# A change to a kernel

A Trainium2 kernel in raw Bass. Each change is traced through the code before it is run; then its result is given, and at the end why.

## The inputs

The reference program's inputs, by name, type and shape:

~~~text
x: float32 [6250, 64]
src: int32 [206250]
dst: int32 [206250]
edge_attr_16: float32 [206250, 16]
edge_attr_64: float32 [206250, 64]
L0_gnn_W_edge: float32 [64, 16]
L0_gnn_b_edge: float32 [64]
L0_gnn_W1: float32 [64, 64]
L0_gnn_b1: float32 [64]
L0_gnn_gamma: float32 [64]
L0_gnn_beta: float32 [64]
L0_gnn_W2: float32 [64, 64]
L0_gnn_b2: float32 [64]
L1_gnn_M_W: float32 [64, 128]
L1_gnn_M_b: float32 [64]
L1_gnn_U_W: float32 [64, 128]
L1_gnn_U_b: float32 [64]
~~~

## The kernel

This version passes the check below.

~~~python
from contextlib import ExitStack
import numpy as np
import concourse.bass as bass
from concourse import mybir
F32 = mybir.dt.float32
I32 = mybir.dt.int32
ALU = mybir.AluOpType
ACT = mybir.ActivationFunctionType
AX_X = mybir.AxisListType.X
N = 6250
D = 64
EDGES = 206250
EDGE_DIM = (16, 64)
NODE_P = 125
NODE_COLS = N // NODE_P
P = 128
BATCH = 13
TILES = 1612
BATCHES = TILES // BATCH
PAIRS = BATCHES // 2
WINDOW = 64
PASSES = -(-N // WINDOW)
ACC_COLS = N + WINDOW + 6
GROUP = 8
GROUPS = [(j, min(GROUP, NODE_COLS - j)) for j in range(0, NODE_COLS, GROUP)]
NG = len(GROUPS)
COL_PAIRS = NODE_COLS // 2
START_GROUP = 4
START_GROUPS = [(q, min(START_GROUP, COL_PAIRS - q), h) for q in range(0, COL_PAIRS, START_GROUP) for h in range(2)]
STAT_CHUNK = 500
STAT_CHUNKS = [(c, min(STAT_CHUNK, N - c)) for c in range(0, N, STAT_CHUNK)]
LN_EPS = 1e-5
BN_EPS = 1e-5
assert NODE_P * NODE_COLS == N and TILES * P >= EDGES and BATCHES * BATCH == TILES and BATCHES % 2 == 0
assert BATCHES <= P
PARAMS = {}
PARAM_COLS = 0
for _name, _width in (("identity", P), ("iota", WINDOW), ("ones", P), ("w_edge", D), ("b_edge", D), ("b2", D), ("m_b", D), ("w1", D),
                      ("w2", D), ("m_node", D), ("m_edge", D), ("u_node", D), ("u_sum", D),
                      ("b1", 1), ("u_b", 1), ("gamma", 1), ("beta", 1), ("eps", 1)):
    PARAMS[_name] = slice(PARAM_COLS, PARAM_COLS + _width)
    PARAM_COLS += _width
class EdgeSems:
    def __init__(self, sem, layer):
        def pair(what):
            return [sem(f"{what}_l{layer}_s{s}") for s in range(2)]
        self.idx_ready = pair("idx_ready")
        self.gathers_begun = sem(f"gathers_begun_l{layer}")
        self.weighting_begun = sem(f"weighting_begun_l{layer}")
        self.pass_begun = sem(f"pass_begun_l{layer}")
        self.rows_landed = pair("rows_landed")
        self.attr_landed = pair("attr_landed")
        self.projected = pair("projected")
        self.added = pair("added")
        self.relu_done = pair("relu_done")
        self.onehot_done = pair("onehot_done")
        self.scattered = pair("scattered")
        self.window_copied = pair("window_copied")
        self.weighted = pair("weighted")
        self.accumulated = pair("accumulated")
def done(k):
    return k + 2
def freed(k):
    return k + 1
def build(nc, x, idx, dst, attr0, attr1, params, out):
    attrs = (attr0, attr1)
    table = [nc.dram_tensor(f"node_table_l{layer}", (N, D), F32, kind="Internal").ap() for layer in range(2)]
    with ExitStack() as ctx:
        def sb(name, shape, dt=F32):
            return ctx.enter_context(nc.sbuf_tensor(name, shape, dt))
        def ps(name, shape):
            return ctx.enter_context(nc.psum_tensor(name, shape, F32))
        def sem(name):
            return ctx.enter_context(nc.semaphore(name))
        par = sb("par", [P, PARAM_COLS])
        idx_all = sb("idx_all", [P, TILES + 2 * BATCH], I32)
        dst_int = sb("dst_int", [P, TILES], I32)
        rel = sb("rel", [P, TILES])
        idx_slot = sb("idx_slot", [P, 2, BATCH], I32)
        rows = sb("rows", [P, 2, BATCH * D])
        attr_buf = sb("attr_buf", [D, 2, BATCH * P])
        pre = sb("pre", [P, 2, BATCH * D])
        msg = sb("msg", [P, 2, BATCH * D])
        onehot = sb("onehot", [P, 2, BATCH, WINDOW])
        window = sb("window", [D, 2, WINDOW])
        acc = sb("acc", [D, ACC_COLS])
        zh = sb("zh", [D, NODE_COLS, NODE_P])
        hT = sb("hT", [2 * D, COL_PAIRS, NODE_P])
        xs = sb("xs", [NODE_P, NODE_COLS, D])
        xc = sb("xc", [NODE_P, NODE_COLS, D])
        sq = sb("sq", [NODE_P, NODE_COLS, D])
        ln_sum = sb("ln_sum", [NODE_P, NODE_COLS])
        ln_mean = sb("ln_mean", [NODE_P, NODE_COLS])
        ln_var = sb("ln_var", [NODE_P, NODE_COLS])
        ln_std = sb("ln_std", [NODE_P, NODE_COLS])
        ln_inv = sb("ln_inv", [NODE_P, NODE_COLS])
        ext = sb("ext", [P, 2, BATCHES])
        lohi = sb("lohi", [P, 4])
        base_row = sb("base_row", [1, BATCHES])
        base_int = sb("base_int", [1, BATCHES], I32)
        flags = sb("flags", [1, 4])
        flag_int = sb("flag_int", [1, 1], I32)
        bn = sb("bn", [D, len(STAT_CHUNKS), nc.vector.BN_STATS_DIM])
        bn_mv = sb("bn_mv", [D, nc.vector.BN_AGGR_DIM])
        bn_t = sb("bn_t", [D, 6])
        ps_edge = [ps(f"ps_edge{s}", [P, 1024]) for s in range(2)]
        ps_win = [ps(f"ps_win{s}", [P, 512]) for s in range(2)]
        ps_table = [[b[0:NODE_P, 0:256] for b in ps_win], [b[0:NODE_P, 512:768] for b in ps_edge]]
        ps_node = [ps(f"ps_node{s}", [P, 512]) for s in range(2)]
        acc_pairs = acc[:, 0:N].rearrange("f (p q h) -> f h q p", h=2, q=COL_PAIRS)
        acc_nodes = acc[:, 0:N].rearrange("f (p j) -> f j p", j=NODE_COLS)
        def prm(name, rows_n=P):
            return par[0:rows_n, PARAMS[name]]
        par_landed = sem("par_landed")
        x_landed = [sem(f"x_landed{g}") for g in range(NG)]
        dst_landed = sem("dst_landed")
        idx_landed = sem("idx_landed")
        range_v = sem("range_v")
        range_t = sem("range_t")
        windows_set = sem("windows_set")
        windows_ready = sem("windows_ready")
        def per_layer(what):
            return [sem(f"{what}_l{layer}") for layer in range(2)]
        summed = per_layer("summed")
        mean_done = per_layer("mean_done")
        centred = per_layer("centred")
        squared = per_layer("squared")
        var_done = per_layer("var_done")
        std_done = per_layer("std_done")
        inv_done = per_layer("inv_done")
        normed = per_layer("normed")
        turned = per_layer("turned")
        turn_copied = per_layer("turn_copied")
        rows_ready = per_layer("rows_ready")
        table_stored = per_layer("table_stored")
        start_mm = per_layer("start_mm")
        started = per_layer("started")
        sums_done = per_layer("sums_done")
        margin_set = sem("margin_set")
        pass_set = per_layer("pass_set")
        bn_stat = sem("bn_stat")
        bn_v = sem("bn_v")
        bn_std = sem("bn_std")
        bn_h = sem("bn_h")
        b2_added = sem("b2_added")
        w2_done = sem("w2_done")
        x1_done = sem("x1_done")
        table_mm = sem("table_mm")
        u_turned = sem("u_turned")
        result_ready = sem("result_ready")
        out_stored = sem("out_stored")
        edge_sems = [EdgeSems(sem, layer) for layer in range(2)]
        block = ctx.enter_context(nc.Block())
        def spread(v, m):
            return v.unsqueeze(2).broadcast_to([NODE_P, m, D])
        def edge_passes(eng, one_pair, first_step=None, last_step=None):
            with eng.Fori(0, PAIRS) as k:
                one_pair(k, k)
            eng.wait_ge(windows_ready, 1)
            more = eng.value_load(flag_int[0:1, 0:1], min_val=0, max_val=1)
            with eng.If(more > 0):
                with eng.Fori(1, PASSES) as q:
                    if first_step is not None:
                        first_step(q)
                    with eng.Fori(0, PAIRS) as k:
                        one_pair(k, q * PAIRS + k)
                if last_step is not None:
                    last_step()
                eng.nop()
            with eng.Else():
                eng.nop()
            eng.nop()
        @block.sync
        def _(sp):
            for g, (j, m) in enumerate(GROUPS):
                sp.dma_start(xs[:, j:j + m, :], x[:, j:j + m, :]).then_inc(x_landed[g], 16)
            sp.dma_start(par[:, :], params).then_inc(par_landed, 16)
            sp.dma_start(dst_int[:, :], dst).then_inc(dst_landed, 16)
            sp.dma_start(idx_all[:, :], idx).then_inc(idx_landed, 16)
            for layer in range(2):
                e, kd = edge_sems[layer], EDGE_DIM[layer]
                rows_of = table[layer].rearrange("(p j) d -> p j d", j=NODE_COLS)
                for g, (j, m) in enumerate(GROUPS):
                    sp.wait_ge(rows_ready[layer], (g + 1) * (layer + 1))
                    sp.dma_start(rows_of[:, j:j + m, :], sq[:, j:j + m, :]).then_inc(table_stored[layer], 16)
                def one_pair(k, n):
                    for s in range(2):
                        sp.wait_ge(e.projected[s], freed(n))
                        sp.dma_start(attr_buf[0:kd, s, :],
                                     attrs[layer][bass.ds(k * 2 + s, 1)].rearrange("a d e -> (a d) e"))\
                            .then_inc(e.attr_landed[s], 16)
                edge_passes(sp, one_pair)
            for g, (j, m) in enumerate(GROUPS):
                sp.wait_ge(result_ready, g + 1)
                sp.dma_start(out[:, j:j + m, :], xc[:, j:j + m, :]).then_inc(out_stored, 16)
            sp.wait_ge(out_stored, 16 * NG)
        @block.gpsimd
        def _(pool):
            pool.memset(acc[:, N:ACC_COLS], 0.0).then_inc(margin_set, 1)
            pool.wait_ge(margin_set, 1)
            def centre(layer, g):
                j, m = GROUPS[g]
                pool.wait_ge(mean_done[layer], g + 1)
                pool.tensor_tensor(xc[:, j:j + m, :], xs[:, j:j + m, :], spread(ln_mean[:, j:j + m], m),
                                   ALU.subtract).then_inc(centred[layer], 1)
            for step in range(NG + 1):
                if step < NG:
                    centre(0, step)
                if step >= 1:
                    j, m = GROUPS[step - 1]
                    pool.wait_ge(par_landed, 16)
                    pool.wait_ge(normed[0], step)
                    pool.tensor_tensor(sq[:, j:j + m, :], xc[:, j:j + m, :],
                                       prm("b_edge", NODE_P).unsqueeze(1).broadcast_to([NODE_P, m, D]), ALU.add)\
                        .then_inc(rows_ready[0], 1)
            for layer in range(2):
                e = edge_sems[layer]
                if layer == 1:
                    pool.wait_ge(turned[0], NG)
                    for g in range(NG):
                        centre(1, g)
                def one_pair(k, n):
                    for s in range(2):
                        pool.wait_ge(e.idx_ready[s], n + 1)
                        pool.wait_ge(e.added[s], freed(n))
                        pool.sem_inc(e.gathers_begun, 1)
                        for t in range(BATCH):
                            pool.indirect_dma_start(
                                out=rows[:, s, t * D:(t + 1) * D], out_offset=None, in_=table[layer],
                                in_offset=bass.IndirectOffsetOnAxis(ap=idx_slot[:, s, t:t + 1], axis=0),
                            ).then_inc(e.rows_landed[s], 16)
                pool.wait_ge(table_stored[layer], 16 * NG)
                edge_passes(pool, one_pair)
        @block.scalar
        def _(act):
            for e in edge_sems:
                for s in range(2):
                    act.sem_inc(e.relu_done[s], 1)
                    act.sem_inc(e.window_copied[s], 1)
            act.wait_ge(par_landed, 16)
            def square(layer, g):
                j, m = GROUPS[g]
                act.wait_ge(centred[layer], g + 1)
                act.activation(sq[:, j:j + m, :], xc[:, j:j + m, :], ACT.Square).then_inc(squared[layer], 1)
            def root(layer, g):
                j, m = GROUPS[g]
                act.wait_ge(var_done[layer], g + 1)
                act.activation(ln_std[:, j:j + m], ln_var[:, j:j + m], ACT.Sqrt,
                               bias=prm("eps", NODE_P), scale=1.0 / D).then_inc(std_done[layer], 1)
            def copy_turned(layer, g):
                j, m = GROUPS[g]
                act.wait_ge(turned[layer], g + 1)
                act.activation(hT[:, j // 2:(j + m) // 2, :],
                               ps_edge[g % 2][:, 0:512].rearrange("f (q p) -> f q p", p=P)[:, 0:m // 2, 0:NODE_P],
                               ACT.Copy).then_inc(turn_copied[layer], 1)
            def start_acc(layer):
                for c, (q, m, h) in enumerate(START_GROUPS):
                    act.wait_ge(start_mm[layer], c + 1)
                    act.activation(acc_pairs[:, h, q:q + m, :],
                                   ps_node[h][0:D, 0:m * NODE_P].rearrange("f (q p) -> f q p", p=NODE_P),
                                   ACT.Identity, bias=prm(("b1", "u_b")[layer], D)).then_inc(started[layer], 1)
            def edges(layer):
                e = edge_sems[layer]
                def one_pair(k, n):
                    for s in range(2):
                        act.wait_ge(e.added[s], done(n))
                        act.wait_ge(e.scattered[s], freed(n))
                        act.activation(msg[:, s, :], pre[:, s, :], ACT.Relu).then_inc(e.relu_done[s], 1)
                        act.wait_ge(e.scattered[s], done(n))
                        act.wait_ge(e.weighted[s], freed(n))
                        act.activation(window[:, s, :], ps_win[s][0:D, 0:WINDOW], ACT.Copy)\
                            .then_inc(e.window_copied[s], 1)
                edge_passes(act, one_pair)
            for step in range(NG + 1):
                if step >= 1:
                    root(0, step - 1)
                if step < NG:
                    square(0, step)
            for g in range(NG):
                copy_turned(0, g)
            start_acc(0)
            edges(0)
            act.wait_ge(bn_v, 1)
            act.activation(bn_t[:, 0:1], bn_mv[:, 1:2], ACT.Sqrt, bias=prm("eps", D)).then_inc(bn_std, 1)
            act.wait_ge(bn_v, 5)
            act.wait_ge(table_stored[0], 16 * NG)
            for step in range(-1, NG + 2):
                if step >= 2:
                    copy_turned(1, step - 2)
                if step + 1 < NG:
                    j, m = GROUPS[step + 1]
                    act.activation(zh[:, j:j + m, :], acc_nodes[:, j:j + m, :], ACT.Relu,
                                   scale=bn_t[:, 2:3], bias=bn_t[:, 4:5]).then_inc(bn_h, 1)
                if 1 <= step <= NG:
                    root(1, step - 1)
                if 0 <= step < NG:
                    square(1, step)
            act.wait_ge(bn_h, NG)
            start_acc(1)
            edges(1)
        @block.tensor
        def _(pe):
            for e in edge_sems:
                for s in range(2):
                    pe.sem_inc(e.projected[s], 1)
                    pe.sem_inc(e.scattered[s], 1)
                    pe.sem_inc(e.weighted[s], 1)
            pe.wait_ge(par_landed, 16)
            def turn(layer, g):
                j, m = GROUPS[g]
                pe.wait_ge(normed[layer], g + 1)
                if g >= 2:
                    pe.wait_ge(turn_copied[layer], g - 1)
                for i in range(m // 2):
                    last = pe.transpose(ps_edge[g % 2][:, i * P:i * P + NODE_P],
                                        xc[:, j + 2 * i:j + 2 * i + 2, :].rearrange("p h d -> p (h d)"),
                                        prm("identity", NODE_P)[:, 0:NODE_P])
                last.then_inc(turned[layer], 1)
            def table_rows(g):
                j, m = GROUPS[g]
                for i in range(m // 2):
                    for h in range(2):
                        last = pe.matmul(ps_table[h][g % 2][:, i * D:(i + 1) * D],
                                         hT[h * D:(h + 1) * D, j // 2 + i, :],
                                         par[h * D:(h + 1) * D, PARAMS["m_node"]], start=True, stop=True)
                last.then_inc(table_mm, 1)
            def start_acc(layer):
                for c, (q, m, h) in enumerate(START_GROUPS):
                    if c >= 2:
                        pe.wait_ge(started[layer], c - 1)
                    pe.matmul(ps_node[h][0:D, 0:m * NODE_P],
                              par[h * D:(h + 1) * D, PARAMS[("w1", "u_node")[layer]]],
                              hT[h * D:(h + 1) * D, q:q + m, :], start=True, stop=True)\
                        .then_inc(start_mm[layer], 1)
                pe.wait_ge(started[layer], len(START_GROUPS))
            def edges(layer):
                e, kd = edge_sems[layer], EDGE_DIM[layer]
                weights = prm(("w_edge", "m_edge")[layer], kd)
                def one_pair(k, n):
                    for s in range(2):
                        pe.wait_ge(e.attr_landed[s], (n + 1) * 16)
                        pe.wait_ge(e.added[s], freed(n))
                        for t in range(BATCH):
                            last = pe.matmul(ps_edge[s][:, t * D:(t + 1) * D],
                                             attr_buf[0:kd, s, t * P:(t + 1) * P], weights,
                                             start=True, stop=True)
                        last.then_inc(e.projected[s], 1)
                        pe.wait_ge(e.relu_done[s], done(n))
                        pe.wait_ge(e.onehot_done[s], n + 1)
                        pe.wait_ge(e.window_copied[s], freed(n))
                        for t in range(BATCH):
                            last = pe.matmul(ps_win[s][0:D, 0:WINDOW], msg[:, s, t * D:(t + 1) * D],
                                             onehot[:, s, t, :], start=(t == 0), stop=(t == BATCH - 1))
                        last.then_inc(e.scattered[s], 1)
                        pe.wait_ge(e.window_copied[s], done(n))
                        pe.wait_ge(e.accumulated[s], freed(n))
                        pe.sem_inc(e.weighting_begun, 1)
                        pe.matmul(ps_node[s][0:D, 0:WINDOW], prm(("w1", "u_sum")[layer], D), window[:, s, :],
                                  start=True, stop=True).then_inc(e.weighted[s], 1)
                edge_passes(pe, one_pair)
            for g in range(NG):
                turn(0, g)
            pe.wait_ge(range_v, 3)
            for i in range(2):
                last = pe.transpose(ps_win[0][0:BATCHES, P * i:P * i + P], ext[:, i, :], prm("identity"))
            last.then_inc(range_t, 1)
            pe.wait_ge(range_v, 6)
            for i in range(2):
                last = pe.transpose(ps_win[1][0:1, P * i:P * i + BATCHES], lohi[0:BATCHES, 2 * i:2 * i + 1],
                                    prm("identity", BATCHES)[:, 0:BATCHES])
            last.then_inc(range_t, 1)
            pe.wait_ge(range_v, 10)
            pe.matmul(ps_win[0][:, 0:BATCHES], prm("ones", 1), base_row[:, :], start=True, stop=True)\
                .then_inc(range_t, 1)
            pe.wait_ge(turn_copied[0], NG)
            start_acc(0)
            pe.wait_ge(windows_ready, 1)
            edges(0)
            pe.wait_ge(sums_done[0], 1)
            for step in range(-1, NG + 2):
                if step >= 2:
                    g = step - 2
                    turn(1, g)
                    pe.wait_ge(turn_copied[1], g + 1)
                    if g >= 2:
                        pe.wait_ge(rows_ready[1], 2 * (g - 1))
                    table_rows(g)
                if step + 1 < NG:
                    g = step + 1
                    pe.wait_ge(bn_h, g + 1)
                    if g >= 2:
                        pe.wait_ge(x1_done, g - 1)
                    j, m = GROUPS[g]
                    for i in range(m):
                        last = pe.matmul(ps_node[g % 2][0:NODE_P, i * D:(i + 1) * D], zh[:, j + i, :],
                                         prm("w2", D), start=True, stop=True)
                    last.then_inc(w2_done, 1)
            pe.wait_ge(x1_done, NG)
            start_acc(1)
            pe.wait_ge(rows_ready[1], 2 * NG)
            edges(1)
            pe.wait_ge(sums_done[1], 1)
            for g, (j, m) in enumerate(GROUPS):
                if g >= 2:
                    pe.wait_ge(result_ready, g - 1)
                for i in range(m):
                    last = pe.transpose(ps_node[g % 2][0:NODE_P, i * D:(i + 1) * D], acc_nodes[:, j + i, :],
                                        prm("identity", D)[:, 0:D])
                last.then_inc(u_turned, 1)
        @block.vector
        def _(dve):
            for e in edge_sems:
                for s in range(2):
                    dve.sem_inc(e.added[s], 1)
                    dve.sem_inc(e.accumulated[s], 1)
            def mean(layer, g):
                j, m = GROUPS[g]
                dve.tensor_reduce(ln_sum[:, j:j + m], xs[:, j:j + m, :], AX_X, ALU.add).then_inc(summed[layer], 1)
                dve.wait_ge(summed[layer], g + 1)
                dve.tensor_scalar(ln_mean[:, j:j + m], ln_sum[:, j:j + m], 1.0 / D, None, ALU.mult)\
                    .then_inc(mean_done[layer], 1)
            def variance(layer, g):
                j, m = GROUPS[g]
                dve.wait_ge(squared[layer], g + 1)
                dve.tensor_reduce(ln_var[:, j:j + m], sq[:, j:j + m, :], AX_X, ALU.add).then_inc(var_done[layer], 1)
            def norm(layer, g):
                j, m = GROUPS[g]
                dve.wait_ge(std_done[layer], g + 1)
                dve.reciprocal(ln_inv[:, j:j + m], ln_std[:, j:j + m]).then_inc(inv_done[layer], 1)
                dve.wait_ge(inv_done[layer], g + 1)
                dve.scalar_tensor_tensor(out=xc[:, j:j + m, :], in0=xc[:, j:j + m, :], scalar=0.0,
                                         in1=spread(ln_inv[:, j:j + m], m), op0=ALU.max, op1=ALU.mult)\
                    .then_inc(normed[layer], 1)
            def window_starts():
                dve.wait_ge(dst_landed, 16)
                dve.tensor_copy(rel[:, :], dst_int[:, :]).then_inc(range_v, 1)
                for i, op in enumerate((ALU.min, ALU.max)):
                    dve.wait_ge(range_v, 1)
                    dve.tensor_reduce(ext[:, i, :], rel[:, :].rearrange("p (b t) -> p b t", t=BATCH), AX_X, op)\
                        .then_inc(range_v, 1)
                dve.wait_ge(range_t, 1)
                for i, op in enumerate((ALU.min, ALU.max)):
                    dve.tensor_reduce(lohi[0:BATCHES, i:i + 1], ps_win[0][0:BATCHES, P * i:P * i + P], AX_X, op)\
                        .then_inc(range_v, 1)
                dve.wait_ge(range_v, 5)
                dve.tensor_tensor(lohi[0:BATCHES, 2:3], lohi[0:BATCHES, 1:2], lohi[0:BATCHES, 0:1], ALU.subtract)\
                    .then_inc(range_v, 1)
                dve.wait_ge(range_t, 2)
                dve.tensor_reduce(flags[:, 0:1], ps_win[1][0:1, P:P + BATCHES], AX_X, ALU.max).then_inc(range_v, 1)
                dve.wait_ge(range_v, 7)
                dve.tensor_scalar(flags[:, 1:2], flags[:, 0:1], float(WINDOW), None, ALU.is_lt).then_inc(range_v, 1)
                dve.tensor_scalar(flags[:, 2:3], flags[:, 0:1], float(WINDOW), None, ALU.is_ge).then_inc(range_v, 1)
                dve.wait_ge(range_v, 8)
                dve.tensor_scalar(base_row[:, :], ps_win[1][0:1, 0:BATCHES], flags[:, 1:2], None, ALU.mult)\
                    .then_inc(range_v, 1)
                dve.wait_ge(range_v, 10)
                dve.tensor_copy(flag_int[:, :], flags[:, 2:3]).then_inc(windows_set, 1)
                dve.tensor_copy(base_int[:, :], base_row[:, :]).then_inc(windows_set, 1)
                dve.wait_ge(range_t, 3)
                dve.tensor_tensor(rel[:, :].rearrange("p (b t) -> p b t", t=BATCH),
                                  rel[:, :].rearrange("p (b t) -> p b t", t=BATCH),
                                  ps_win[0][:, 0:BATCHES].unsqueeze(2).broadcast_to([P, BATCHES, BATCH]),
                                  ALU.subtract).then_inc(windows_set, 1)
                dve.wait_ge(windows_set, 3)
                dve.sem_inc(windows_ready, 1)
            def copy_idx(layer, s, batch):
                dve.tensor_copy(idx_slot[:, s, :], idx_all[:, bass.ds(batch * BATCH, BATCH)])\
                    .then_inc(edge_sems[layer].idx_ready[s], 1)
            def edges(layer):
                e = edge_sems[layer]
                def one_pair(k, n):
                    for s in range(2):
                        batch = k * 2 + s
                        dve.wait_ge(e.scattered[s], freed(n))
                        dve.tensor_tensor(onehot[:, s, :, :],
                                          prm("iota").unsqueeze(1).broadcast_to([P, BATCH, WINDOW]),
                                          rel[:, bass.ds(batch * BATCH, BATCH)].unsqueeze(2)
                                          .broadcast_to([P, BATCH, WINDOW]),
                                          ALU.is_equal).then_inc(e.onehot_done[s], 1)
                        dve.wait_ge(e.rows_landed[s], (n + 1) * 16 * BATCH)
                        dve.wait_ge(e.projected[s], done(n))
                        dve.wait_ge(e.relu_done[s], freed(n))
                        dve.tensor_tensor(pre[:, s, :], ps_edge[s][:, 0:BATCH * D], rows[:, s, :], ALU.add)\
                            .then_inc(e.added[s], 1)
                        copy_idx(layer, s, batch + 2)
                        start = dve.value_load(base_int[0:1, bass.ds(batch, 1)], min_val=0, max_val=N)
                        dve.wait_ge(e.weighted[s], done(n))
                        dve.wait_ge(e.accumulated[1 - s], done(n) if s else freed(n))
                        dve.tensor_tensor(acc[:, bass.ds(start, WINDOW)], acc[:, bass.ds(start, WINDOW)],
                                          ps_node[s][0:D, 0:WINDOW], ALU.add).then_inc(e.accumulated[s], 1)
                def move_windows(by, at):
                    dve.tensor_scalar(rel[:, :], rel[:, :], -float(by), None, ALU.add).then_inc(pass_set[layer], 1)
                    dve.tensor_scalar(base_row[:, :], base_row[:, :], float(by), None, ALU.add)\
                        .then_inc(pass_set[layer], 1)
                    dve.wait_ge(pass_set[layer], at + 2)
                    dve.tensor_copy(base_int[:, :], base_row[:, :]).then_inc(pass_set[layer], 1)
                    dve.wait_ge(pass_set[layer], at + 3)
                    dve.sem_inc(e.pass_begun, 1)
                def next_pass(q):
                    dve.wait_ge(e.accumulated[1], q * PAIRS + 1)
                    move_windows(WINDOW, (q - 1) * 3)
                def first_pass_again():
                    dve.wait_ge(e.accumulated[1], PASSES * PAIRS + 1)
                    move_windows(-WINDOW * (PASSES - 1), (PASSES - 1) * 3)
                edge_passes(dve, one_pair, next_pass, first_pass_again)
            dve.wait_ge(idx_landed, 16)
            for s in range(2):
                copy_idx(0, s, s)
            for step in range(NG + 1):
                if step < NG:
                    dve.wait_ge(x_landed[step], 16)
                    mean(0, step)
                if step >= 1:
                    variance(0, step - 1)
                    norm(0, step - 1)
            window_starts()
            dve.wait_ge(centred[0], NG)
            dve.tensor_tensor(xs[:, :, :], xs[:, :, :],
                              prm("b2", NODE_P).unsqueeze(1).broadcast_to([NODE_P, NODE_COLS, D]), ALU.add)\
                .then_inc(b2_added, 1)
            dve.wait_ge(started[0], len(START_GROUPS))
            dve.wait_ge(margin_set, 1)
            edges(0)
            dve.drain().then_inc(sums_done[0], 1)
            dve.wait_ge(sums_done[0], 1)
            for s in range(2):
                copy_idx(1, s, s)
            for c, (a, w) in enumerate(STAT_CHUNKS):
                dve.bn_stats(bn[:, c, :], acc[:, a:a + w]).then_inc(bn_stat, 1)
            dve.wait_ge(bn_stat, len(STAT_CHUNKS))
            dve.bn_aggr(bn_mv[:, :], bn[:, :, :]).then_inc(bn_v, 1)
            dve.wait_ge(bn_std, 1)
            dve.reciprocal(bn_t[:, 1:2], bn_t[:, 0:1]).then_inc(bn_v, 1)
            dve.wait_ge(bn_v, 2)
            dve.tensor_tensor(bn_t[:, 2:3], bn_t[:, 1:2], prm("gamma", D), ALU.mult).then_inc(bn_v, 1)
            dve.wait_ge(bn_v, 3)
            dve.tensor_tensor(bn_t[:, 3:4], bn_t[:, 2:3], bn_mv[:, 0:1], ALU.mult).then_inc(bn_v, 1)
            dve.wait_ge(bn_v, 4)
            dve.tensor_tensor(bn_t[:, 4:5], prm("beta", D), bn_t[:, 3:4], ALU.subtract).then_inc(bn_v, 1)
            for step in range(NG + 2):
                if step < NG:
                    j, m = GROUPS[step]
                    dve.wait_ge(b2_added, 1)
                    dve.wait_ge(w2_done, step + 1)
                    dve.tensor_tensor(xs[:, j:j + m, :], xs[:, j:j + m, :],
                                      ps_node[step % 2][0:NODE_P, 0:m * D].rearrange("p (j d) -> p j d", d=D),
                                      ALU.add).then_inc(x1_done, 1)
                    dve.wait_ge(x1_done, step + 1)
                    mean(1, step)
                if 1 <= step <= NG:
                    variance(1, step - 1)
                if step >= 2:
                    g = step - 2
                    j, m = GROUPS[g]
                    dve.wait_ge(table_mm, g + 1)
                    for h in range(2):
                        dve.tensor_tensor(
                            sq[:, j:j + m, :].rearrange("p (q h) d -> p h q d", h=2)[:, h, :, :],
                            ps_table[h][g % 2][:, 0:m // 2 * D].rearrange("p (q d) -> p q d", d=D),
                            prm("m_b", NODE_P).unsqueeze(1).broadcast_to([NODE_P, m // 2, D]), ALU.add)\
                            .then_inc(rows_ready[1], 1)
                if 1 <= step <= NG:
                    norm(1, step - 1)
            dve.wait_ge(started[1], len(START_GROUPS))
            edges(1)
            dve.drain().then_inc(sums_done[1], 1)
            for g, (j, m) in enumerate(GROUPS):
                dve.wait_ge(u_turned, g + 1)
                dve.scalar_tensor_tensor(out=xc[:, j:j + m, :],
                                         in0=ps_node[g % 2][0:NODE_P, 0:m * D].rearrange("p (j d) -> p j d", d=D),
                                         scalar=0.0, in1=xs[:, j:j + m, :], op0=ALU.max, op1=ALU.add)\
                    .then_inc(result_ready, 1)
def laid_out(x, src, dst, edge_attr_16, edge_attr_64, L0_gnn_W_edge, L0_gnn_b_edge, L0_gnn_W1, L0_gnn_b1,
             L0_gnn_gamma, L0_gnn_beta, L0_gnn_W2, L0_gnn_b2, L1_gnn_M_W, L1_gnn_M_b, L1_gnn_U_W, L1_gnn_U_b):
    def tiles(a, fill):
        padded = np.full(TILES * P, fill, np.int32)
        padded[:EDGES] = a
        return padded.reshape(TILES, P).T
    def features(a):
        padded = np.zeros((TILES * P, a.shape[1]), np.float32)
        padded[:EDGES] = a
        return np.ascontiguousarray(padded.reshape(BATCHES, BATCH * P, -1).transpose(0, 2, 1))
    params = np.zeros((P, PARAM_COLS), np.float32)
    def put(name, block):
        params[:block.shape[0], PARAMS[name]] = block
    put("identity", np.eye(P, dtype=np.float32))
    put("iota", np.tile(np.arange(WINDOW, dtype=np.float32), (P, 1)))
    put("ones", np.ones((1, P), np.float32))
    put("eps", np.full((P, 1), LN_EPS, np.float32))
    put("w_edge", L0_gnn_W_edge.T)
    put("b_edge", np.tile(L0_gnn_b_edge, (P, 1)))
    put("w1", np.tile(L0_gnn_W1.T, (2, 1)))
    put("w2", L0_gnn_W2.T)
    put("b2", np.tile(L0_gnn_b2, (P, 1)))
    put("m_node", np.tile(L1_gnn_M_W[:, :D].T, (2, 1)))
    put("m_b", np.tile(L1_gnn_M_b, (P, 1)))
    put("m_edge", L1_gnn_M_W[:, D:].T)
    put("u_node", np.tile(L1_gnn_U_W[:, :D].T, (2, 1)))
    put("u_b", L1_gnn_U_b[:, None])
    put("u_sum", L1_gnn_U_W[:, D:].T)
    put("b1", L0_gnn_b1[:, None])
    put("gamma", L0_gnn_gamma[:, None])
    put("beta", L0_gnn_beta[:, None])
    idx = tiles(src, 0)
    return {
        "x": np.ascontiguousarray(x).reshape(NODE_P, NODE_COLS, D),
        "idx": np.ascontiguousarray(np.concatenate([idx, idx[:, :2 * BATCH]], axis=1)),
        "dst": np.ascontiguousarray(tiles(dst, N)),
        "attr0": features(edge_attr_16),
        "attr1": features(edge_attr_64),
        "params": params,
    }
def kernel(**inputs):
    import concourse.bacc as bacc
    from concourse.bass_utils import run_bass_kernel_spmd
    arrays = laid_out(**{name: np.asarray(a) for name, a in inputs.items()})
    nc = bacc.Bacc("TRN2", target_bir_lowering=False, num_devices=1)
    ins = [nc.dram_tensor(name, a.shape, mybir.dt.from_np(a.dtype), kind="ExternalInput").ap()
           for name, a in arrays.items()]
    out = nc.dram_tensor("out", (NODE_P, NODE_COLS, D), F32, kind="ExternalOutput").ap()
    build(nc, *ins, out)
    result = run_bass_kernel_spmd(nc, [arrays], core_ids=[0])
    return result.results[0]["out"].reshape(N, D)
~~~

## The check

Each version is built for the chip and then run in the instruction-level simulator with its race detector on. The run must end, and the outputs must be finite and agree with the reference within bounds. A version can fail by a data race, a semaphore race, a deadlock, NaN or inf, wrong values, a read of memory that it has not written, or a refusal by the build. The simulator fills memory that was never written with NaN and refuses most reads of bytes that still belong to an earlier tile. The race detector takes semaphore waits and drains, with what follows from them, as order. Queue order serves between TensorE's matmuls and transposes, except in the row-tile case below; on another engine it does not order a compute instruction's write after an earlier compute instruction's read, whatever the distance. It also counts as data races, when nothing orders them, two engines on one PSUM bank and 32-partition quadrant, reads included; two matmuls from different row tiles of one tiling mode into one bank and quadrant; and two Pool instructions in which different Q7 cores both read or both write the same 16 partitions, the cores being counted from each operand's start partition. A wait on an engine's compute instruction covers its earlier compute instructions. Most reads of SBUF or PSUM bytes last written under another tensor's name are refused, padding included.

## Change 1, to the kernel above

~~~diff
--- before.py
+++ after.py
@@ -36,7 +36,7 @@
 PARAMS = {}
 PARAM_COLS = 0
 for _name, _width in (("identity", P), ("iota", WINDOW), ("ones", P), ("w_edge", D), ("b_edge", D), ("b2", D), ("m_b", D), ("w1", D),
-                      ("w2", D), ("m_node", D), ("m_edge", D), ("u_node", D), ("u_sum", D),
+                      ("w2_twice", 2 * D), ("m_node_twice", 2 * D), ("m_edge", D), ("u_node", D), ("u_sum", D),
                       ("b1", 1), ("u_b", 1), ("gamma", 1), ("beta", 1), ("eps", 1)):
     PARAMS[_name] = slice(PARAM_COLS, PARAM_COLS + _width)
     PARAM_COLS += _width
@@ -84,7 +84,7 @@
         onehot = sb("onehot", [P, 2, BATCH, WINDOW])
         window = sb("window", [D, 2, WINDOW])
         acc = sb("acc", [D, ACC_COLS])
-        zh = sb("zh", [D, NODE_COLS, NODE_P])
+        zh = sb("zh", [2 * D, COL_PAIRS, NODE_P])
         hT = sb("hT", [2 * D, COL_PAIRS, NODE_P])
         xs = sb("xs", [NODE_P, NODE_COLS, D])
         xc = sb("xc", [NODE_P, NODE_COLS, D])
@@ -104,8 +104,8 @@
         bn_mv = sb("bn_mv", [D, nc.vector.BN_AGGR_DIM])
         bn_t = sb("bn_t", [D, 6])
         ps_edge = [ps(f"ps_edge{s}", [P, 1024]) for s in range(2)]
+        iota = ps_edge[0][:, 1024 - WINDOW:1024]
         ps_win = [ps(f"ps_win{s}", [P, 512]) for s in range(2)]
-        ps_table = [[b[0:NODE_P, 0:256] for b in ps_win], [b[0:NODE_P, 512:768] for b in ps_edge]]
         ps_node = [ps(f"ps_node{s}", [P, 512]) for s in range(2)]
         acc_pairs = acc[:, 0:N].rearrange("f (p q h) -> f h q p", h=2, q=COL_PAIRS)
         acc_nodes = acc[:, 0:N].rearrange("f (p j) -> f j p", j=NODE_COLS)
@@ -142,6 +142,7 @@
         bn_v = sem("bn_v")
         bn_std = sem("bn_std")
         bn_h = sem("bn_h")
+        iota_set = sem("iota_set")
         b2_added = sem("b2_added")
         w2_done = sem("w2_done")
         x1_done = sem("x1_done")
@@ -181,7 +182,7 @@
                 e, kd = edge_sems[layer], EDGE_DIM[layer]
                 rows_of = table[layer].rearrange("(p j) d -> p j d", j=NODE_COLS)
                 for g, (j, m) in enumerate(GROUPS):
-                    sp.wait_ge(rows_ready[layer], (g + 1) * (layer + 1))
+                    sp.wait_ge(rows_ready[layer], g + 1)
                     sp.dma_start(rows_of[:, j:j + m, :], sq[:, j:j + m, :]).then_inc(table_stored[layer], 16)
                 def one_pair(k, n):
                     for s in range(2):
@@ -289,13 +290,15 @@
                     copy_turned(1, step - 2)
                 if step + 1 < NG:
                     j, m = GROUPS[step + 1]
-                    act.activation(zh[:, j:j + m, :], acc_nodes[:, j:j + m, :], ACT.Relu,
-                                   scale=bn_t[:, 2:3], bias=bn_t[:, 4:5]).then_inc(bn_h, 1)
+                    for h in range(2):
+                        act.activation(zh[h * D:(h + 1) * D, j // 2:(j + m) // 2, :],
+                                       acc_pairs[:, h, j // 2:(j + m) // 2, :], ACT.Relu,
+                                       scale=bn_t[:, 2:3], bias=bn_t[:, 4:5]).then_inc(bn_h, 1)
                 if 1 <= step <= NG:
                     root(1, step - 1)
                 if 0 <= step < NG:
                     square(1, step)
-            act.wait_ge(bn_h, NG)
+            act.wait_ge(bn_h, 2 * NG)
             start_acc(1)
             edges(1)
         @block.tensor
@@ -316,14 +319,12 @@
                                         xc[:, j + 2 * i:j + 2 * i + 2, :].rearrange("p h d -> p (h d)"),
                                         prm("identity", NODE_P)[:, 0:NODE_P])
                 last.then_inc(turned[layer], 1)
-            def table_rows(g):
+            def node_rows(to, features, weights, g):
                 j, m = GROUPS[g]
                 for i in range(m // 2):
-                    for h in range(2):
-                        last = pe.matmul(ps_table[h][g % 2][:, i * D:(i + 1) * D],
-                                         hT[h * D:(h + 1) * D, j // 2 + i, :],
-                                         par[h * D:(h + 1) * D, PARAMS["m_node"]], start=True, stop=True)
-                last.then_inc(table_mm, 1)
+                    last = pe.matmul(to[0:NODE_P, 2 * i * D:2 * (i + 1) * D], features[:, j // 2 + i, :],
+                                     prm(weights), start=True, stop=True)
+                return last
             def start_acc(layer):
                 for c, (q, m, h) in enumerate(START_GROUPS):
                     if c >= 2:
@@ -383,21 +384,17 @@
                     turn(1, g)
                     pe.wait_ge(turn_copied[1], g + 1)
                     if g >= 2:
-                        pe.wait_ge(rows_ready[1], 2 * (g - 1))
-                    table_rows(g)
+                        pe.wait_ge(rows_ready[1], g - 1)
+                    node_rows(ps_win[g % 2], hT, "m_node_twice", g).then_inc(table_mm, 1)
                 if step + 1 < NG:
                     g = step + 1
-                    pe.wait_ge(bn_h, g + 1)
+                    pe.wait_ge(bn_h, 2 * (g + 1))
                     if g >= 2:
                         pe.wait_ge(x1_done, g - 1)
-                    j, m = GROUPS[g]
-                    for i in range(m):
-                        last = pe.matmul(ps_node[g % 2][0:NODE_P, i * D:(i + 1) * D], zh[:, j + i, :],
-                                         prm("w2", D), start=True, stop=True)
-                    last.then_inc(w2_done, 1)
+                    node_rows(ps_node[g % 2], zh, "w2_twice", g).then_inc(w2_done, 1)
             pe.wait_ge(x1_done, NG)
             start_acc(1)
-            pe.wait_ge(rows_ready[1], 2 * NG)
+            pe.wait_ge(rows_ready[1], NG)
             edges(1)
             pe.wait_ge(sums_done[1], 1)
             for g, (j, m) in enumerate(GROUPS):
@@ -473,7 +470,7 @@
                         batch = k * 2 + s
                         dve.wait_ge(e.scattered[s], freed(n))
                         dve.tensor_tensor(onehot[:, s, :, :],
-                                          prm("iota").unsqueeze(1).broadcast_to([P, BATCH, WINDOW]),
+                                          iota.unsqueeze(1).broadcast_to([P, BATCH, WINDOW]),
                                           rel[:, bass.ds(batch * BATCH, BATCH)].unsqueeze(2)
                                           .broadcast_to([P, BATCH, WINDOW]),
                                           ALU.is_equal).then_inc(e.onehot_done[s], 1)
@@ -513,6 +510,8 @@
                 if step >= 1:
                     variance(0, step - 1)
                     norm(0, step - 1)
+            dve.wait_ge(par_landed, 16)
+            dve.tensor_copy(iota, prm("iota")).then_inc(iota_set, 1)
             window_starts()
             dve.wait_ge(centred[0], NG)
             dve.tensor_tensor(xs[:, :, :], xs[:, :, :],
@@ -520,6 +519,7 @@
                 .then_inc(b2_added, 1)
             dve.wait_ge(started[0], len(START_GROUPS))
             dve.wait_ge(margin_set, 1)
+            dve.wait_ge(iota_set, 1)
             edges(0)
             dve.drain().then_inc(sums_done[0], 1)
             dve.wait_ge(sums_done[0], 1)
@@ -553,12 +553,10 @@
                     g = step - 2
                     j, m = GROUPS[g]
                     dve.wait_ge(table_mm, g + 1)
-                    for h in range(2):
-                        dve.tensor_tensor(
-                            sq[:, j:j + m, :].rearrange("p (q h) d -> p h q d", h=2)[:, h, :, :],
-                            ps_table[h][g % 2][:, 0:m // 2 * D].rearrange("p (q d) -> p q d", d=D),
-                            prm("m_b", NODE_P).unsqueeze(1).broadcast_to([NODE_P, m // 2, D]), ALU.add)\
-                            .then_inc(rows_ready[1], 1)
+                    dve.tensor_tensor(sq[:, j:j + m, :],
+                                      ps_win[g % 2][0:NODE_P, 0:m * D].rearrange("p (j d) -> p j d", d=D),
+                                      prm("m_b", NODE_P).unsqueeze(1).broadcast_to([NODE_P, m, D]), ALU.add)\
+                        .then_inc(rows_ready[1], 1)
                 if 1 <= step <= NG:
                     norm(1, step - 1)
             dve.wait_ge(started[1], len(START_GROUPS))
@@ -583,6 +581,10 @@
     params = np.zeros((P, PARAM_COLS), np.float32)
     def put(name, block):
         params[:block.shape[0], PARAMS[name]] = block
+    def twice(w):
+        both = np.zeros((2 * D, 2 * D), np.float32)
+        both[:D, :D] = both[D:, D:] = w
+        return both
     put("identity", np.eye(P, dtype=np.float32))
     put("iota", np.tile(np.arange(WINDOW, dtype=np.float32), (P, 1)))
     put("ones", np.ones((1, P), np.float32))
@@ -590,9 +592,9 @@
     put("w_edge", L0_gnn_W_edge.T)
     put("b_edge", np.tile(L0_gnn_b_edge, (P, 1)))
     put("w1", np.tile(L0_gnn_W1.T, (2, 1)))
-    put("w2", L0_gnn_W2.T)
+    put("w2_twice", twice(L0_gnn_W2.T))
     put("b2", np.tile(L0_gnn_b2, (P, 1)))
-    put("m_node", np.tile(L1_gnn_M_W[:, :D].T, (2, 1)))
+    put("m_node_twice", twice(L1_gnn_M_W[:, :D].T))
     put("m_b", np.tile(L1_gnn_M_b, (P, 1)))
     put("m_edge", L1_gnn_M_W[:, D:].T)
     put("u_node", np.tile(L1_gnn_U_W[:, :D].T, (2, 1)))
~~~

### Trace

**Step 1. The hunks.**
- `PARAMS`: `w2`, `m_node` become `w2_twice`, `m_node_twice`, 128 columns each.
- `zh` becomes `[128, 25, 125]`, paired like `hT`.
- `iota = ps_edge[0][:, 960:1024]` is new; `ps_table` goes.
- New semaphore `iota_set`.
- SP waits `rows_ready[layer] >= g + 1`.
- ACT writes `zh` in two halves, so `bn_h` rises by 2 per group; the final wait is `2 * NG`.
- `table_rows` becomes `node_rows`, a K=128 matmul per column pair.
- PE: table rows go to `ps_win[g % 2]`, w2 rows to `ps_node[g % 2]`; the `rows_ready[1]` and `bn_h` waits are rescaled.
- The one-hot compare reads `iota` from PSUM.
- DVE copies `prm("iota")` into PSUM and waits on `iota_set`.
- DVE writes `sq` in one instruction, one `rows_ready[1]` increment per group.
- Host: `twice(w)` builds block-diagonal weights.

**Step 2. Where `iota` lies.** `ps_edge[0]` is `[128, 1024]` fp32, 4096 bytes per partition. The Trainium skill, "PSUM — Partial Sum Buffer", gives 2 KiB per bank. The PSUM tensors take 4096 + 4096 + 4 × 2048 = 16384 bytes, the whole 16 KiB, so each starts on a bank boundary. Columns 0..511 of `ps_edge[0]` are its first bank and 512..1023 its second. `iota` is columns 960..1023: the second bank, all four quadrants.

The edge projection writes `ps_edge[s][:, t * D:(t + 1) * D]` for t = 0..12, columns 0..831. Trips t = 0..7 fill the first bank. Trips t = 8..12 write columns 512..831, in the second bank, on all 128 partitions, since `lhsT` has `P` columns. The bytes are disjoint from `iota`, but for s = 0 the bank and quadrants are shared.

**Step 3. The first write of `iota`.** Does `dve.tensor_copy(iota, prm("iota"))` meet another engine in that bank? It is an fp32 write to PSUM by VectorE, which is legal, and `dve.wait_ge(par_landed, 16)` covers its source. Meanwhile `turn(0, g)` writes at most column 3·128 + 125 = 509, and `copy_turned` reads within 0..511, both in the first bank. PE enters `edges(0)` after `pe.wait_ge(windows_ready, 1)`, raised after `dve.wait_ge(windows_set, 3)`. Those increments come from DVE compute instructions later than the copy, and a wait on a compute instruction covers its engine's earlier compute instructions. The first read follows `dve.wait_ge(iota_set, 1)`. Matmuls with `start=True` clear written-bits, not data, so the values survive. The old `ps_table[1]` writes to columns 512..767 are gone. The write is ordered on both sides.

**Step 4. The one-hot read, n = 0, s = 0.** The operand is legal, with one PSUM input and `rel` in SBUF. Is the read kept apart from the PE writes of step 2?

DVE before the compare: `dve.wait_ge(e.scattered[0], freed(0))`, value 1, met by PE's opening `sem_inc`. The earlier waits are `started[0]`, `margin_set` and `iota_set`, all raised before or independently of PE's `edges(0)`. So no wait puts the read after the projection matmuls.

PE before the projection: `attr_landed[0] >= 16` is a DMA count, and SP issues that DMA after `projected[0] >= 1` (preset) and the `rows_ready[0]` waits. `added[0] >= freed(0) = 1` is met by DVE's opening `sem_inc`. `windows_ready` precedes the compare in DVE's stream. The only wait on the compare is `pe.wait_ge(e.onehot_done[s], n + 1)`, which stands after `last.then_inc(e.projected[s], 1)`. DVE's `wait_ge(e.projected[s], done(n))` stands after the compare.

Neither side waits for the other. Matmuls t = 8..12 write the second bank of `ps_edge[0]` while DVE reads columns 960..1023 of the same bank and quadrants. The check counts two engines on one bank and quadrant as a race, reads included. The same PSUM page reports the collision on trn2 even for disjoint columns of one bank.

**Step 5. Other trips.** n = 0, s = 1: the compare follows DVE's wait `projected[0] >= 2`, so the n = 0 writes are complete. PE's next s = 0 projection (n = 1) follows, in its stream, `onehot_done[1] >= 1`, so this read is ordered on both sides.

n = 1, s = 0: DVE has waited `weighted[1] >= done(0) = 2`, which covers PE work up to the end of pair 0. PE then needs `attr_landed[0] >= 32` and `added[0] >= 2`, the add of pair 0, which precedes this compare. The compare and the projection are again unordered. For n = 30 (`added[0] >= 31`) and n = 61 (`added[0] >= 62`) PE likewise waits only for the previous pair's add. Every s = 0 trip of both layers carries the conflict.

**Step 6. `rows_ready[1]` counts.** NG = 7 (six groups of 8, one of 2). DVE increments once per group, reaching 7. SP waits 1..7. PE waits `g - 1` before reusing `ps_win[g % 2]`: g = 2 needs 1 (group 0 read), g = 6 needs 5 (group 4 read). `rows_ready[1] >= 7` precedes `edges(1)`, so `ps_win` is free for the scatter. For layer 0, `(g + 1) * 1` is unchanged. The counts agree.

**Step 7. `zh` and `bn_h`.** `acc_pairs` maps node = 50p + 2q + h, so column j = 2q + h. Group 0 writes pairs 0..3, group 3 pairs 12..15, group 6 pair 24, each in both halves. All of `zh` is written before its read, because PE waits `bn_h >= 2, 8, 14`. ACT reaches 14 and waits 14 before `start_acc(1)` overwrites `acc`. For h = 1 the input and the scale and bias pointers start at partition 0 and the output at 64. The Trainium skill does not say whether the build accepts that shift on ScalarE, so this stays open.

**Step 8. `node_rows`.** `lhsT` is `[128, 125]`, `rhs` `[128, 128]`, the output `[125, 128]` at columns 128i. With i ≤ 3 it ends at 512, inside one bank. Output column h·64 + d equals Σ_f features[h·64 + f, p]·W[f, d], the zero blocks removing the other half, and both halves are finite. Columns read as `p (j d)` give j = 2i + h, matching `xs` and `sq`. Each matmul has `start=True, stop=True`, so cleared bits cost nothing. Reuse of `ps_node` stays guarded by `x1_done >= g - 1`, and first use by `sums_done[0]`. All are full-row tiles, ordered by the queue. The removed `table_rows` held no waits; `turn_copied[1] >= g + 1` remains. `par` grows by 512 bytes per partition and `zh` shrinks by 12500.

**Step 9. Weighing.** The counts, layouts and the first `iota` write close. The open item is the partition shift in step 7, a possible build refusal that nothing printed confirms. The certain fault is in step 4: the DVE read of `iota` and the PE writes t = 8..12 share a bank with no ordering wait, on every schedule, from the first pair of layer 0. The forecast is a data race, a PSUM bank conflict on the second bank of `ps_edge[0]`.

Verdict before the run: it fails with a data race (chance of passing: 4 in 100).

### Result

The version failed with a data race.

~~~text
PsumBankConflict: PSUM bank conflict (core 0): PE WRITE(ps_edge0) and the earlier DVE READ(ps_edge0) both use PSUM bank 1, partitions 0-31, and nothing orders them: the earlier instruction is DVE instruction #53 and engine PE is only synchronized with DVE instructions through #51.
Prior Instruction I-1860 : DVE TensorTensor out=[dt.float32@onehot_set:[[1664, 128], [1, 832]]] in=[dt.float32@ps_edge0_set+960:[[1024, 128], [0, 13], [1, 64]], dt.float32@rel_set:R[DVE_tmp_1867][[1612, 128], [1, 13], [0, 64]]] op=AluOpType.is_equal  update:S[onehot_done_l0_s0]++1
Current Instruction I-1171 :  PE Matmult out=[dt.float32@ps_edge0_set+512:[[1024, 128], [1, 64]]] in=[dt.float32@par_set+320:[[1093, 16], [1, 64]], dt.float32@attr_buf_set+1024:[[3328, 16], [1, 128]]] start_tensor_calc=True stop_tensor_calc=True tile_size=(32, 128) tile_position=(0, 0) 
~~~

## Trying a fix

Step 4 found it. DVE #53, updating `onehot_done_l0_s0`, reads `ps_edge0_set+960`; I-1171 is trip t = 8, writing `ps_edge0_set+512`, bank 1. PE knows DVE only through #51. A PE wait for slot 0's compare before projection keeps `iota` in PSUM, where no bank is unused.

~~~diff
--- before.py
+++ after.py
@@ -340,4 +340,6 @@
                 def one_pair(k, n):
                     for s in range(2):
+                        if s == 0:
+                            pe.wait_ge(e.onehot_done[0], n + 1)
                         pe.wait_ge(e.attr_landed[s], (n + 1) * 16)
                         pe.wait_ge(e.added[s], freed(n))
~~~

The wait puts each slot 0 projection after its compare; `projected[0] >= done(n - 1)` already puts that compare after the earlier projection, and slot 1 is ordered both ways. A cycle is the new risk, but the compare needs only `scattered[0] >= freed(n)` and earlier DVE work, fed by earlier PE work. No count or space changes. What remains is a hidden fault in layer 1's block-diagonal path or the partition-shifted `zh` write. Chance of passing: 91 in 100.

The patched version passed the check.

The run confirms that one wait orders each slot 0 compare before its projection, and the check found no second fault; the patched version was not run on a chip. The patch cures the fault. It gives up the overlap of that compare with the projection, including trips t = 0..7, which write the other bank. A wait placed before t = 8 would likely keep that part, but no run tested it. The later `onehot_done` wait is now redundant for slot 0.

## Why change 1 failed

The deciding rule comes from the check: two engines on one PSUM bank and quadrant must be ordered, even on disjoint columns. Before the change the compare read `prm("iota")` from SBUF, and in the edge loop DVE read `ps_edge[s]` only after `projected[s] >= done(n)`.

A chip would be harmed whenever the two accesses overlap in time (not run). The Trainium skill, "PSUM — Partial Sum Buffer", reports a collision error and mostly wrong read data for a TensorE write overlapping a VectorE read, disjoint columns included.

The trace in hindsight. Step 4 decided it, building on step 2's bank arithmetic, and both hold. Step 5's account also holds: only the s = 0 trips lacked order, and the patched version passes with a wait for those alone. Step 7's doubt about the ScalarE partition shift for h = 1 is settled for the build and the simulator: the patched version keeps those lines and passed. Chip behaviour of that shift is not run. Step 2's bank alignment was inferred from the 16384-byte total, and the message's "bank 1" agrees with it.

To carry over. When a constant is moved into unused columns of a PSUM tensor, compute its bank and quadrants and list every access, read or write, that another engine makes to them while the constant is written or in use. Each access to the constant must be ordered against every one of those, because disjoint columns in one bank and quadrant still collide.
